# A change to a kernel

A Trainium2 kernel in raw Bass. Each change is traced through the code before it is run; then its result is given, and at the end why.

## The inputs

From the reference program:

~~~python
kernel_name = 'mk_xattn_ffn_d2_seqx_r4_1a9d7b'
~~~

The reference program's inputs, by name, type and shape:

~~~text
x: float32 [4, 512, 512]
ctx_1024: float32 [4, 512, 256]
L0_xattn_in_proj_w: float32 [512, 256]
L0_xattn_conv_w: float32 [512, 4]
L0_xattn_conv_b: float32 [512]
L0_xattn_x_proj_w: float32 [48, 512]
L0_xattn_dt_proj_w: float32 [512, 16]
L0_xattn_dt_proj_b: float32 [512]
L0_xattn_A_log: float32 [512, 16]
L0_xattn_D: float32 [512]
L0_ffn_gate_weight: float32 [64, 512]
L0_ffn_gate_up_proj: float32 [64, 384, 512]
L0_ffn_down_proj: float32 [64, 512, 192]
L0_ffn_similarity: float32 [64, 64]
L1_xattn_Wq: float32 [512, 2048]
L1_xattn_Wk: float32 [256, 2048]
L1_xattn_Wv: float32 [256, 2048]
L1_xattn_Wo: float32 [2048, 512]
L1_xattn_gq: float32 [128]
L1_xattn_gk: float32 [128]
L1_ffn_w1: float32 [2048, 512]
L1_ffn_w2: float32 [512, 2048]
~~~

## The kernel

This version passes the check below. Parts that the changes do not touch are left out, as marked.

~~~python
import concourse.bass as bass
from concourse import mybir
from contextlib import ExitStack
FP32 = mybir.dt.float32
F32R = mybir.dt.float32r
BF16 = mybir.dt.bfloat16
I32 = mybir.dt.int32
U32 = mybir.dt.uint32
ALU = mybir.AluOpType
ACT = mybir.ActivationFunctionType
AX = mybir.AxisListType
P = 128
BATCH, SEQ, DM = 4, 512, 512
ST = SEQ // P
NT = BATCH * ST
EPS = 1e-5
CD = 256
KC = CD // P
DI = 512
EC = DI // P
DS = 16
DR = 16
TAPS = 4
G = 2
NG = DS // G
NE, TOPK, SELK, THRESH = 64, 8, 4, 0.5
FI = 192
KD = DM // P
# ... lines 29 to 35 stand in the diff
EARLY = 26
KVS = BATCH * (SEQ // P) * (NH * HD // DM)
DF = 2048
KF = DF // P
FN = DM * DF // P
MAGIC = 1.5 * 2.0 ** 23
QMAX = 127.0
# ... lines 43 to 46 left out
def wait(eng, sem, value):
    if not isinstance(value, int) or value > 0:
        eng.wait_ge(sem, value)
# ... lines 50 to 53 left out
def kv_product(pe, out, m, s):
    b, t, hg = kv_step(s)
    n = 0
    for k in range(KC):
        for x, w in ((0, 0), (0, 1), (1, 0)):
            mm = pe.matmul(out, m.ctx_t[:, b, x, k, t * P:(t + 1) * P], m.w_kv[w][:, k, hg * DM:(hg + 1) * DM],
                           start=n == 0, stop=n == 3 * KC - 1)
            n += 1
    return mm
def send(pool, m, n):
    k, t = n // NT, n % NT
    return pool.indirect_dma_start(m.rows_dram, bass.IndirectOffsetOnAxis(ap=m.pos[:, k, t:t + 1], axis=0),
                                   m.xn[:, t, :], None)
class Pipe:
    def __init__(self, nc, ctx):
        self.nc, self.ctx = nc, ctx
    def sb(self, name, shape, dt=FP32):
        return self.ctx.enter_context(self.nc.sbuf_tensor(name, shape, dt))
    def ps(self, name, shape, dt=FP32):
        return self.ctx.enter_context(self.nc.psum_tensor(name, shape, dt))
    def sem(self, name):
        return self.nc.alloc_semaphore(name)
def make_constants(nc, c):
    const_made = c.const_made
    with nc.Block() as block:
        @block.gpsimd
        def _(pool):
            pool.memset(c.ident[:, :], 0.0).then_inc(const_made, 1)
            pool.memset(c.power[:, :], -0.5)
            pool.wait_ge(const_made, 1)
            pool.affine_select(out=c.ident[:, :], in_=c.ident[:, :], compare_op=ALU.not_equal, fill=1.0,
# ... lines 85 to 115 left out
            pool.tensor_tensor(out=c.rstd[:, first:NT], in0=vare[:, first:NT], in1=c.power[:, first:NT],
                               op=ALU.pow).then_inc(rooted, 1)
def state_space(nc, c, m, d):
    with ExitStack() as ctx:
        p = Pipe(nc, ctx)
        block = ctx.enter_context(nc.Block())
# ... lines 122 to 128 stand in the diff
        conv_w = p.sb("conv_w", [P, EC, TAPS])
        conv_b, dt_b, d_skip = p.sb("conv_b", [P, EC]), p.sb("dt_b", [P, EC]), p.sb("d_skip", [P, EC])
        a_log, a_neg = p.sb("a_log", [P, EC * DS]), p.sb("a_neg", [P, EC * DS])
# ... lines 132 to 153 stand in the diff
        v_made, mag_made, pos_made = p.sem("v_made"), p.sem("mag_made"), p.sem("pos_made")
        exp_made, log_made, den_made = p.sem("exp_made"), p.sem("log_made"), p.sem("den_made")
        rest_made, both_made = p.sem("rest_made"), p.sem("both_made")
        sum_made, neg_made = p.sem("sum_made"), p.sem("minus_made")
        w_in_loaded, conv_loaded = p.sem("w_in_loaded"), p.sem("conv_loaded")
# ... lines 159 to 168 stand in the diff
            b, s = q // STEPS, q % STEPS
            return b, s, b * EC + s // PAIR * 2 + s % 2
# ... lines 171 to 176 stand in the diff
            return x_pad[:, ec, TAPS - 1:]
        @block.sync
# ... lines 179 to 196 stand in the diff
                             zeros[:, :].rearrange("p (a n) -> p a n", a=1).broadcast_to([P, n, DM])).then_inc(filled, 16)
            sp.dma_start(w_in[:, :, :], d["in_proj"].rearrange("(c p) e -> p c e", p=P)).then_inc(w_in_loaded, 16)
            load_ctx(0)
            sp.dma_start(conv_w[:, :, :], d["conv_w"].rearrange("(c p) k -> p c k", p=P)).then_inc(conv_loaded, 16)
            sp.dma_start(w_x[:, :, :], d["x_proj"].rearrange("(c p) e -> p c e", p=P)).then_inc(small_loaded, 16)
            sp.dma_start(w_dt[:, :], d["dt_proj"]).then_inc(small_loaded, 16)
# ... lines 203 to 206 left out
            sp.dma_start(a_log[:, :].rearrange("p (c n) -> p c n", n=DS),
                         d["a_log"].rearrange("(c p) n -> p c n", p=P)).then_inc(small_loaded, 16)
            sp.dma_start(c.X[:, :, :], d["x"].rearrange("(t p) n -> p t n", p=P)).then_inc(x_loaded, 16)
            load_ctx(1)
            store_bc(0)
            sp.wait_ge(ready, 1)
            fills = 0
            for g in range(GROUPS):
# ... lines 215 to 227 stand in the diff
                        fills += 1
            sp.wait_ge(filled, 16 * fills)
# ... lines 230 to 238 stand in the diff
                for k in range(TAPS):
                    mm = pe.matmul(out[:, :], conv_diag[:, ec * TAPS + k, :], x_pad[:, ec, k:k + SEQ],
                                   start=k == 0, stop=k == TAPS - 1)
                mm.then_inc(conv_done, 1)
            def project_u(b, out):
                pe.wait_ge(u_made, b * EC + EC)
                for ec in range(EC):
                    mm = pe.matmul(out[0:DR + 2 * DS, :], w_x[:, ec, :], u[:, b % 2, ec, :], start=ec == 0, stop=ec == EC - 1)
                mm.then_inc(dbc_made, 1)
# ... lines 248 to 250 left out
            def turn(n, out):
                b, ec = n // EC, n % EC
                pe.wait_ge(x_loaded, 16)
                pe.matmul(out[:, :].rearrange("p (j l) -> p j l", j=ST), c.ident[:, :],
                          c.X[:, b * ST:(b + 1) * ST, ec * P:(ec + 1) * P], start=True, stop=False)
                pe.wait_ge(y_gated, n + 1)
                for j in range(ST):
                    tr = pe.matmul(out[:, j * P:(j + 1) * P], gated[:, n % 2, j * P:(j + 1) * P], c.ident[:, :],
                                   start=False, stop=j == ST - 1)
                tr.then_inc(y_turned, 1)
            def sum_up(b, ec, out):
# ... lines 262 to 265 left out
                pe.matmul(out[:, :], c.ident[:, :], log_part(ec), start=True, stop=False)
                pe.matmul(out[:, :], c.ident[:, :], mag[:, ec, :], start=False, stop=False)
                pe.matmul(out[:, :], minus[:, :], den[:, ec, :], start=False, stop=False)
                pe.matmul(out[:, :], c.ident[:, :], pos[:, ec, :], start=False, stop=True).then_inc(sum_made, 1)
# ... lines 270 to 275 left out
            def also(b, s):
                nb, n = b + 1, b * EC
                nn = nb * EC
                more = nb < BATCH
# ... lines 280 to 337 left out
                if s == 27:
                    pe.wait_ge(pos_made, nn + 4)
                    sum_up(nb, 1, bank[1])
                if s == 29:
                    emptied(nn)
                    sum_up(nb, 2, bank[0])
# ... lines 344 to 349 stand in the diff
            pe.wait_ge(diag_made, 1)
            for ec in range(EC):
                pe.wait_ge(x_copied, ec + 1)
                convolve(ec, first_bank[ec])
            pe.wait_ge(small_loaded, 96)
            project_u(0, bank[0])
            for ec in range(EC):
                project_dt(0, ec, first_bank[ec])
            for q in range(BATCH * STEPS):
                b, s, n = block_of(q)
                e, r = s % 2, s % PAIR
                if r == e:
                    if n < 2:
                        emptied(EC - 1)
# ... lines 364 to 373 stand in the diff
            last = BATCH * EC
            pe.wait_ge(x_added, last - 2)
            turn(last - 2, bank[1])
            turn(last - 1, bank[0])
        @block.scalar
        def _(act):
            def keep_x(b, ec, out):
                act.wait_ge(x_made, b * EC + ec + 1)
                act.wait_ge(delta_made, (b - 1) * EC + ec + 1)
                act.activation(x_pad[:, ec, TAPS - 1:], out[:, :], ACT.Copy).then_inc(x_copied, 1)
            def keep_dbc(b, out):
# ... lines 385 to 387 left out
                act.activation(dbc[:, :], out[0:DR + 2 * DS, :], ACT.Copy).then_inc(dbc_copied, 1)
# ... lines 389 to 424 left out
            def decays(q):
                b, s, n = block_of(q)
                act.wait_ge(delta_made, n + 1)
                wait(act, scanned, q - 1)
                for g in range(G):
                    i = n % EC * DS + s % PAIR // 2 * G + g
                    e = act.activation(decay[q % 2][:, g * SEQ + 1:(g + 1) * SEQ], slot(delta, n)[:, 1:], ACT.Exp,
                                       scale=a_neg[:, i:i + 1])
                e.then_inc(decay_made, 1)
            def also(b, s):
# ... lines 435 to 452 left out
                if nb == BATCH:
# ... lines 454 to 493 left out
            for q in range(BATCH * STEPS):
# ... lines 495 to 498 left out
                also(q // STEPS, q % STEPS)
            last = BATCH * EC
# ... lines 501 to 503 left out
        def _(pool):
            def waits(sem, value):
                if value > 0:
                    pool_waits(pool, c, sem, value)
            def after_sums(b, s):
                n = (b + 1) * EC
                if b == 0 and s < 4:
                    waits((both_made, rest_made, delta_made, du_made)[s], 4)
                if b > 0 and s == 0:
                    waits(du_made, b * EC + 4)
                if b < 0 or b + 1 == BATCH:
                    return
                if s in (26, 30):
                    waits(den_made, n + (s - 26) // 2 + 2)
                if s in (28, 29, 31):
                    waits(du_made, n + (28, 29, 31).index(s) + 1)
# ... lines 520 to 536 stand in the diff
            def keep_x_first(ec, out):
                dve.wait_ge(x_made, ec + 1)
                dve.tensor_copy(x_pad[:, ec, TAPS - 1:], out[:, :]).then_inc(x_copied, 1)
            def keep_dbc_first(out):
                dve.wait_ge(dbc_made, 1)
                dve.tensor_copy(dbc[:, :], out[0:DR + 2 * DS, :]).then_inc(dbc_copied, 1)
            def boths(ecs):
                for ec in ecs:
# ... lines 545 to 566 left out
            def make_du(b, ec, out):
# ... lines 568 to 571 left out
                wait(dve, input_made, (b - 1) * STEPS)
                dve.tensor_tensor(out=slot(du, n), in0=out[:, :], in1=slot(u, n), op=ALU.mult).then_inc(du_made, 1)
            def dens(b, ecs):
                for ec in ecs:
                    dve.wait_ge(exp_made, b * EC + ec + 1)
                    dve.tensor_scalar(out=den[:, ec, :], in0=mag[:, ec, :], scalar1=1.0, scalar2=-1.0,
                                      op0=ALU.add, op1=ALU.add).then_inc(den_made, 1)
# ... lines 579 to 596 stand in the diff
                wait(dve, y_turned, n - 1)
                dve.tensor_tensor(out=gated[:, n % 2, :], in0=ps_y[n % 2][:, :], in1=gate[:, n % EC, :], op=ALU.mult)\
                    .then_inc(y_gated, 1)
            def also(b, s):
                n, nb = b * EC, b + 1
                if b == 0 and s == 0:
                    dens(0, (2, 3))
# ... lines 604 to 615 left out
                if s == PAIR - 1:
                    apply_gate(n)
                if s == PAIR:
                    apply_gate(n + 1)
                if nb == BATCH:
# ... lines 621 to 634 left out
            for i in range(2):
                edge = dve.memset(decay[i][:, :].rearrange("p (g l) -> p g l", g=G)[:, :, 0:1], 0.0)
            edge.then_inc(ready, 1)
            dve.wait_ge(conv_loaded, 16)
            for i in range(EC * TAPS):
                diag = dve.tensor_scalar(out=conv_diag[:, i, :], in0=c.ident[:, :],
# ... lines 641 to 643 left out
            for ec in range(EC):
                dve.tensor_scalar(out=d_diag[:, ec, :], in0=c.ident[:, :], scalar1=d_skip[:, ec:ec + 1],
                                  scalar2=None, op0=ALU.mult)
            dve.tensor_scalar(out=minus[:, :], in0=c.ident[:, :], scalar1=-1.0, scalar2=None, op0=ALU.mult)\
# ... lines 648 to 665 left out
            dens(0, (0, 1))
            boths((0, 1))
            rests((0, 1))
            deltas((0, 1))
            dus((0, 1))
            scan(0)
# ... lines 672 to 678 stand in the diff
def router_logits(nc, c, m, d):
    with ExitStack() as ctx:
        p = Pipe(nc, ctx)
        block = ctx.enter_context(nc.Block())
        w_gate = m.w_gate
        xn_t = p.sb("xn_t", [P, 2, KD, P])
# ... lines 685 to 692 left out
        pieces = [(m.raw_wv[:, k, :], [m.w_kv[h][:, k, :] for h in range(2)], m.wv_here) for k in range(KC)]
        pieces += [(m.raw_ctx[:, b, :], [flat(m.ctx_t[:, b, h, :, :]) for h in range(2)], m.ctx_here)
                   for b in range(BATCH)]
        @block.gpsimd
        def _(pool):
            for i, (src, out, here) in enumerate(pieces):
                pool_waits(pool, c, kv_high, i + 1)
                pool.tensor_tensor(out=out[1], in0=src, in1=out[0], op=ALU.subtract)
# ... lines 701 to 709 left out
        def _(pe):
            pe.wait_ge(m.gate_loaded, 16)
            for t in range(NT + 1):
                if t < NT:
# ... lines 714 to 716 left out
                    for k in range(KD):
                        tr = pe.transpose(ps_xt[t % 2][:, k * P:(k + 1) * P], m.xn[:, t, k * P:(k + 1) * P],
                                          c.ident[:, :])
                    tr.then_inc(xn_turned, 1)
                if t >= 1:
# ... lines 722 to 725 left out
                    for k in range(KD):
                        mm = pe.matmul(ps_l[s % 2][:, :], xn_t[:, s % 2, k, :], w_gate[:, k, :],
                                       start=k == 0, stop=k == KD - 1)
                    mm.then_inc(logits_made, 1)
        @block.scalar
        def _(act):
            def high(src, out, here):
                act.wait_ge(here, 16)
                act.activation(out[0], src, ACT.Copy).then_inc(kv_high, 1)
# ... lines 735 to 744 left out
def route(nc, c, m, d):
    with ExitStack() as ctx:
# ... lines 747 to 752 left out
        before = p.sb("before", [P, P], BF16)
# ... lines 754 to 832 left out
        def _(dve):
# ... lines 834 to 838 left out
            def spread(x, last=NE):
                return x.rearrange("p (a b) -> p a b", b=1).broadcast_to([x.shape[0], x.shape[1], last])
# ... lines 841 to 892 left out
            dve.tensor_copy(map_b[:, :], map_col[:, :].broadcast_to([NE, P])).then_inc(mapped, 1)
            dve.wait_ge(map_spread, 1)
            link(dve.tensor_copy(map_row[:, :], ps_map[:, :]))
            map_all = map_row[:, :].rearrange("p (a e) -> p a e", a=1).broadcast_to([P, NT, NE])
# ... lines 897 to 915 left out
            base_all = base[:, :].rearrange("p (a e) -> p a e", a=1).broadcast_to([P, H, NE])
# ... lines 917 to 919 left out
            link(dve.tensor_tensor(out=lt[:, :, :],
                                   in0=end[:, :].rearrange("p (a e) -> p a e", a=1).broadcast_to([P, 2, NE]),
# ... lines 922 to 949 left out
        def _(pe):
# ... lines 951 to 957 left out
            for t in range(NT):
# ... lines 959 to 961 left out
                mm = pe.matmul(ps_sc[:, :], second[:, t, :], ones[:, 0:1], **st)
            mm.then_inc(counted, 1)
            values(16, 18)
            pe.wait_ge(mapped, 1)
            pe.matmul(ps_map[:, :], map_b[:, :], c.ident[0:NE, 0:NE], start=True, stop=True).then_inc(map_spread, 1)
# ... lines 967 to 976 left out
            for h in range(2):
                mm = pe.matmul(ps_te[:, h * P:(h + 1) * P], te[:, h:h + 1], c.ident[:, :], start=True, stop=True)
            mm.then_inc(te_turned, 1)
            values(37, KVS)
def dispatch(nc, c, m, d):
    with ExitStack() as ctx:
        p = Pipe(nc, ctx)
        block = ctx.enter_context(nc.Block())
        KB = 8
        G4, NG4 = ST, BATCH
# ... lines 987 to 1033 left out
        def _(pe):
            pe.sem_inc(k_turned, G4)
            def product(hg, s, n):
                pe.wait_ge(k_kept, s + 1)
                pe.wait_ge(raw_low, hg + 1)
                b, t, i = n // ST, n % ST, 0
                for k in range(KC):
                    for x, w in ((0, 0), (0, 1), (1, 0)):
                        mm = pe.matmul(ps_k[n % KB][:, :], m.ctx_t[:, b, x, k, t * P:(t + 1) * P],
                                       m.w_kv[w][:, k, bass.ds(hg * DM, DM)], start=i == 0, stop=i == 3 * KC - 1)
                        i += 1
                mm.then_inc(k_made, 1)
            def turn(hg, s, n):
                pe.wait_ge(k_normed, s + 1)
                for h in range(ST):
                    tr = pe.transpose(ps_k[n % KB][:, h * P:(h + 1) * P], k_n[:, n % G4, h * P:(h + 1) * P],
                                      c.ident[:, :])
                tr.then_inc(k_turned, 1)
            rolled(pe, product, turn)
# ... lines 1053 to 1079 left out
        def _(dve):
# ... lines 1081 to 1083 left out
            def root(hg, g):
# ... lines 1085 to 1101 left out
                assert done[0] == ROOT_STEPS
# ... lines 1103 to 1110 left out
            with dve.Fori(0, ST) as hg:
                for g in range(NG4):
# ... lines 1113 to 1119 left out
                    for s, n in steps(hg, g):
                        dve.wait_ge(k_turned, s + 1)
                        dve.tensor_tensor(out=by_head(k_n[:, n % G4, :]), in0=by_head(ps_k[n % KB][:, :]),
                                          in1=rs[:, g % 2, n % G4 * ST:(n % G4 + 1) * ST]
                                          .rearrange("p (h n) -> p h n", n=1).broadcast_to([P, ST, HD]),
                                          op=ALU.mult).then_inc(k_normed, 1)
def experts(nc, c, m, d):
    with ExitStack() as ctx:
# ... lines 1128 to 1179 left out
        def pairs(eng):
            return eng.value_load(m.table[0:1, T_PAIRS:T_PAIRS + 1], min_val=NE // 2, max_val=MAXT // 2)
        @block.gpsimd
        def _(pool):
# ... lines 1184 to 1189 left out
            def expert(e4, slot, first=False, last=False):
                e = e4 * WS + slot
                if not first:
                    done = pool.value_load(m.table[0:1, bass.ds(e4 * WS + (T_END + slot - WS), 1)], min_val=1,
                                           max_val=MAXT)
# ... lines 1195 to 1206 left out
            def load_heads(kind, j):
                if kind == "w_q":
# ... lines 1209 to 1215 left out
            def split_heads(kind, j, n, following):
# ... lines 1217 to 1226 left out
                for h in range(2):
                    to = (m.wq_dram[bass.ds(j * 2 + h, 1), :, :, :, :].rearrange("a p x k n -> (a p) (x k n)")
                          if kind == "w_q" else
# ... lines 1230 to 1254 left out
        def _(sp):
            np = pairs(sp)
            def load(i, par):
                sp.dma_start(rows[par][:, :], m.rows_dram[bass.ds(i * P, P), :]).then_inc(rows_loaded[par], 16)
# ... lines 1259 to 1265 left out
            def store(i, par):
                sp.wait_ge(y_made, i + 3)
                sp.dma_start(m.y_dram[bass.ds(i * P, P), :], y[par][:, :]).then_inc(y_stored[par], 16)
# ... lines 1269 to 1281 left out
        def _(pe):
            for s in (gu_made, hid_turned, out_made):
                pe.sem_inc(s, 2)
            def turn_rows(i, j, par, first=False):
                pe.wait_ge(rows_loaded[par], j * 16 + 16)
                pe.wait_ge(rows_low, i + 1)
                for k in range(KD):
                    tr = pe.transpose(ps_x[par][:, k * P:(k + 1) * P], rows[par][:, k * P:(k + 1) * P],
                                      c.ident[:, :])
                tr.then_inc(rows_turned, 1)
            def gate_up(i, par, e, slot):
# ... lines 1293 to 1296 left out
                for k in range(KD):
                    for x, w in ((0, 0), (0, 1), (1, 0)):
                        mm = pe.matmul(ps_gu[par][:, :], rows_t[par][x][:, k, :],
# ... lines 1300 to 1302 left out
                mm.then_inc(gu_made, 1)
            def turn_hidden(i, par):
                pe.wait_ge(hid_made, i + 3)
                pe.wait_ge(hid_t_made, i + 1)
                for k in range(2):
                    tr = pe.transpose(ps_h[par][:, k * P:(k + 1) * P],
                                      hid[par][:, k * FI // 2:(k + 1) * FI // 2], c.ident[:, :])
                tr.then_inc(hid_turned, 1)
            def down(i, par, e, slot):
# ... lines 1312 to 1314 left out
                for k in range(2):
                    mm = pe.matmul(ps_o[par][:, :], hid_t[par][:, k, :],
                                   w_dn[:, ds1(slot), k, :].rearrange("p a f -> p (a f)"),
                                   start=k == 0, stop=k == 1)
                mm.then_inc(out_made, 1)
# ... lines 1320 to 1335 left out
        def _(act):
# ... lines 1337 to 1346 left out
            def load_ff(n):
# ... lines 1348 to 1351 left out
                src, parts = ff_chunk(n)
                to = raw_ff[:, n % RS, :]
                act.dma_start(to.rearrange("p (k n) -> p k n", k=parts) if parts else to, src)\
# ... lines 1355 to 1369 left out
            def ternary(j, par):
# ... lines 1371 to 1380 left out
                if j == NC + 5 and par == 0:
                    act.wait_ge(sums_stored, 16)
                    act.dma_start(every[:, :], m.sums_dram.broadcast_to([P, 2 * P])).then_inc(every_loaded, 16)
# ... lines 1384 to 1478 left out
def attention(nc, c, m, d):
    with ExitStack() as ctx:
# ... lines 1481 to 1484 left out
        NPP = BATCH * NH // U
        NU = BATCH * NH
# ... lines 1487 to 1490 left out
        def halves(name, shape):
            return p.sb(name + "_high", shape, F32R), p.sb(name + "_low", shape, F32R)
# ... lines 1493 to 1517 left out
        ps_o, ps_y = p.ps("ps_o", [P, SEQ]), p.ps("ps_yo", [P, DM])
# ... lines 1519 to 1535 left out
        def arriving(u, i):
            b, n = u // NH, u % NH * 3 + i
            if b + 1 >= BATCH or not 0 <= n < PER:
                return None
            return b * PER + n, (b + 1) * ST + n // TOPK, n % TOPK
        def token_tile(u, lag):
            b, k = u // NH, u % NH - lag
            if b + 1 >= BATCH or k not in STATS:
# ... lines 1544 to 1547 left out
        last_banks = [ps_y, ps_s[0], ps_s[1], ps_p[0]]
# ... lines 1549 to 1585 left out
        def _(pe):
            def product(out, terms):
                n = 3 * len(terms)
                i = 0
                for lhs, rhs in terms:
                    for a, b in ((0, 0), (0, 1), (1, 0)):
                        mm = pe.matmul(out, lhs[a], rhs[b], start=i == 0, stop=i == n - 1)
                        i += 1
                return mm
# ... lines 1595 to 1598 left out
            def q_product(pp, k):
# ... lines 1600 to 1604 left out
                product(ps_q[:, :], [((w_q[:, par, 0, i, :], w_q[:, par, 1, i, :]), (moving(b, 0, i), moving(b, 1, i)))
                                     for i in range(KD)]).then_inc(q_made, 1)
            def q_sums(pp, k):
# ... lines 1608 to 1610 left out
                for t in range(ST):
                    mm = pe.matmul(ps_b[:, t:t + 1], q_sq[:, t * P:(t + 1) * P], ones[:, 0:1], start=True, stop=True)
                mm.then_inc(qsum_made, 1)
            def scores(pp, k, qt):
# ... lines 1615 to 1620 left out
                product(ps_s[qt % 2][:, :], [(both(q_t, lambda x: x[:, par, qt * P:(qt + 1) * P]),
                                              both(k_t, lambda x: x[:, par, :]))]).then_inc(s_made, 1)
            def turn(pp, k, qt):
# ... lines 1624 to 1626 left out
                for kt in range(ST):
                    tr = pe.transpose(ps_p[qt % 2][:, kt * P:(kt + 1) * P], prob[:, qt, kt * P:(kt + 1) * P],
                                      c.ident[:, :])
                tr.then_inc(p_turned, 1)
            def value(pp, k):
# ... lines 1632 to 1635 left out
                product(ps_o[:, :], [(both(v_s, lambda x: x[:, par, kt * P:(kt + 1) * P]),
                                      both(prob_t, lambda x: x[:, kt, :])) for kt in range(ST)])\
                    .then_inc(pv_made, 1)
            def output(pp, grp, t, bank=ps_y):
# ... lines 1640 to 1643 left out
                wait(pe, y_added, g * ST + t if bank is ps_y else 0)
                wait(pe, t_low, tokens_turned[0])
                product(bank[:, :], [(both(o_t, lambda x: x[:, grp, h, t * P:(t + 1) * P]),
# ... lines 1647 to 1649 left out
            def turn_token(pp, k):
                u = pp * U + k
                tok = token_tile(u, 2)
                if tok:
# ... lines 1654 to 1656 left out
                    for i in range(KD):
                        tr = pe.transpose(ps_y[:, i * P:(i + 1) * P], xn[:, i * P:(i + 1) * P], c.ident[:, :])
# ... lines 1659 to 1662 left out
            def prologue(pe):
                for t in range(ST):
                    pe.wait_ge(f_normed, t + 1)
                    for i in range(KD):
                        tr = pe.transpose(first_banks[t][:, i * P:(i + 1) * P], prob[:, t, i * P:(i + 1) * P],
                                          c.ident[:, :])
# ... lines 1669 to 1700 left out
        def _(act):
# ... lines 1702 to 1747 left out
            def token_part(pp, k):
                tok = token_tile(pp * U + k, 2)
                if tok:
# ... lines 1751 to 1753 left out
                    copy(x_part(tok[1], 0), ps_y[:, :].rearrange("p (k l) -> p k l", k=KD), t_high)
# ... lines 1755 to 1782 left out
        def _(pool):
            def waits(sem, value):
                pool_waits(pool, c, sem, value)
            def k_part(pp, k):
                u, par = pp * U + k, k % 2
                waits(k_high, u + 1)
                pool.tensor_tensor(out=k_t[1][:, par, :], in0=raw_k[:, par, :], in1=k_t[0][:, par, :],
                                   op=ALU.subtract).then_inc(k_low, 1)
            def v_part(pp, k):
                u, par = pp * U + k, k % 2
                waits(v_high, u + 1)
                pool.tensor_tensor(out=v_s[1][:, par, :], in0=raw_v[:, par, :], in1=v_s[0][:, par, :],
                                   op=ALU.subtract).then_inc(v_low, 1)
            def q_root(pp, k):
                u = pp * U + k
                waits(q_mean, u + 1)
                pool.tensor_tensor(out=q_rs[:, k % 2, :], in0=q_ms[:, :], in1=c.power[:, 0:ST], op=ALU.pow)\
                    .then_inc(q_rooted, 1)
            def normalize(pp, k, qt):
                u = pp * U + k
                waits(rden_made, u * 2 + qt // 2 + 1)
                pool.tensor_scalar(out=prob[:, qt, :], in0=prob[:, qt, :], scalar1=rden[:, qt:qt + 1], scalar2=1.0,
                                   op0=ALU.mult, op1=ALU.mult).then_inc(p_normed, 1)
            def gather(pp, k, i):
                piece = arriving(pp * U + k, i)
                if piece:
                    g, t, kk = piece
                    wait(pool, added, g - RING + 1)
                    pool.indirect_dma_start(got[:, g % RING, :], None, m.y_dram,
                                            bass.IndirectOffsetOnAxis(ap=m.pos[:, kk, t:t + 1], axis=0))\
                        .then_inc(arrived[g % RING], 16)
            def token_root(pp, k):
                tok = token_tile(pp * U + k, 1)
                if tok:
                    waits(t_eps, tok[0] + 1)
                    pool.tensor_tensor(out=c.rstd[:, tok[1]:tok[1] + 1], in0=vare[:, :], in1=c.power[:, 0:1],
                                       op=ALU.pow).then_inc(t_rooted, 1)
            def ended_root(pp, k):
                b, k = (pp * U + k) // NH - 1, (pp * U + k) % NH - HG
                if b >= 0 and k == ST + 1:
                    waits(e_eps, b + 1)
                    pool.tensor_tensor(out=c.rstd[:, b * ST:(b + 1) * ST], in0=f_vare[:, :], in1=c.power[:, 0:ST],
                                       op=ALU.pow).then_inc(e_rooted, 1)
            def prologue(pool):
                def root(t):
                    waits(f_eps, t + 1)
                    pool.tensor_tensor(out=c.rstd[:, t:t + 1], in0=f_vare[:, t:t + 1], in1=c.power[:, 0:1],
                                       op=ALU.pow).then_inc(f_rooted, 1)
                for t in range(ST):
                    for k in range(TOPK):
                        if t >= 2:
                            pool.wait_ge(f_added, (t - 2) * TOPK + k + 1)
                        pool.indirect_dma_start(first_slot(t, k), None, m.y_dram,
# ... lines 1836 to 1863 left out
        def _(dve):
# ... lines 1865 to 1902 left out
            def add(pp, grp, t, bank=ps_y):
# ... lines 1904 to 1956 left out
            def token_part(pp, k):
                tok = token_tile(pp * U + k, 2)
                if tok:
                    n, t = tok
                    low(x_part(t, 1), ps_y[:, :].rearrange("p (k l) -> p k l", k=KD), x_part(t, 0), t_high, n + 1, t_low)
# ... lines 1962 to 2032 left out
def feed_forward(nc, c, m):
    with ExitStack() as ctx:
        p = Pipe(nc, ctx)
        block = ctx.enter_context(nc.Block())
        ident = p.sb("ident_b", [P, P], BF16)
# ... lines 2038 to 2047 left out
        ps_y = p.ps("ps_fy", [P, DM])
# ... lines 2049 to 2062 left out
        def _(pe):
            def turn_x(t, par):
                pe.wait_ge(xq_made, t + 1)
                wait(pe, xq_kept, t)
                for k in range(KD):
                    tr = pe.transpose(ps_x[:, k * P:(k + 1) * P], xq[par][:, k * P:(k + 1) * P], ident[:, :])
                tr.then_inc(xq_turned, 1)
            def up(t, par):
                pe.wait_ge(xq_kept, t + 1)
                for n in range(4):
                    wait(pe, gelu_made, t * 4 + n - 3)
                    for k in range(KD):
                        mm = pe.matmul(ps_h[n][:, :], xq_t[par][:, k, :], m.w1q[:, k, n * SEQ:(n + 1) * SEQ],
                                       start=k == 0, stop=k == KD - 1)
                    mm.then_inc(h_made, 1)
            def turn_h(t, par):
                for i in range(2):
                    pe.wait_ge((hq_made, hq_half_made)[i], t + 1)
                    wait(pe, hq_kept, t * 2 + i - 1)
                    for k in range(8):
                        tr = pe.transpose(ps_t[i][:, k * P:(k + 1) * P],
                                          hq[par][:, (i * 8 + k) * P:(i * 8 + k + 1) * P], ident[:, :])
                    tr.then_inc(hq_turned, 1)
            def down(t, par):
# ... lines 2087 to 2089 left out
                for k in range(KF):
                    if k % 8 == 0:
                        pe.wait_ge(hq_kept, t * 2 + k // 8 + 1)
                    mm = pe.matmul(ps_y[:, :], hq_t[:, k, :], m.w2q[:, k, :], start=k == 0, stop=k == KF - 1)
                mm.then_inc(y_made, 1)
# ... lines 2095 to 2135 left out
        def _(dve):
# ... lines 2137 to 2171 left out
            def add(t, par):
                dve.wait_ge(y_made, t + 1)
                x = c.X[:, ds1(t), :].rearrange("p a l -> p (a l)")
                dve.scalar_tensor_tensor(out=x, in0=ps_y[:, :], scalar=stat[:, t % 4, 5:6], in1=x,
# ... lines 2176 to 2180 left out
            dve.tensor_copy(ident[:, :], c.ident[:, :]).then_inc(ident_made, 1)
# ... lines 2182 to 2185 left out
def program(nc, d, out, stages=STAGES):
    with ExitStack() as ctx:
# ... lines 2188 to 2190 left out
        c.ident = p.sb("ident", [P, P])
        c.power = p.sb("power", [P, P])
        c.rstd = p.sb("rstd", [P, NT])
        c.nbias = p.sb("nbias", [P, NT])
        c.w_step = p.sb("w_step", [P, 2])
        c.ternary_dram = [nc.dram_tensor(f"ternary{i}_dram", [P, FN], BF16, kind="Internal").ap() for i in range(2)]
        c.pool_passed = nc.alloc_semaphore("pool_passed")
        c.const_made = nc.alloc_semaphore("const_made")
# ... lines 2199 to 2207 stand in the diff
            scratch = lambda name, shape, dt=FP32: nc.dram_tensor(name, shape, dt, kind="Internal").ap()
            m.sums_dram = scratch("sums_dram", [1, 2 * P])
            m.k_dram = scratch("k_dram", [BATCH, ST, ST, P, DM])
            m.v_dram = scratch("v_dram", [BATCH, ST, ST, P, DM])
            m.wq_dram = scratch("wq_dram", [NH, P, 2, KD, HD])
            m.wo_dram = scratch("wo_dram", [NH, P, 2, DM])
# ... lines 2214 to 2218 left out
            with nc.cleanup_on_exit():
                with ExitStack() as first:
# ... lines 2221 to 2225 left out
                    m.ctx_t = q.sb("kv_ctx", [P, BATCH, 2, KC, SEQ], F32R)
                    m.w_kv = [q.sb(f"kv_w{i}", [P, KC, NH * HD], F32R) for i in range(2)]
                    with ExitStack() as raws:
                        q = Pipe(nc, raws)
                        m.raw_wv = q.sb("raw_wv", [P, KC, NH * HD])
                        m.raw_ctx = q.sb("raw_ctx", [P, BATCH, KC * SEQ])
                        m.wv_here, m.ctx_here = q.sem("wv_here"), q.sem("ctx_here")
                        m.w_gate, m.gate_loaded = q.sb("w_gate", [P, KD, NE]), q.sem("gate_loaded")
                        norm_statistics(nc, c, "n1", [
# ... lines 2235 to 2237 left out
                            (m.raw_ctx[:, :, :].rearrange("p b (k l) -> p (b k) l", k=KC),
                             d["ctx_t"].rearrange("(b k p) l -> p (b k) l", p=P, k=KC), m.ctx_here)])
                        router_logits(nc, c, m, d)
                    q = Pipe(nc, first)
                    m.raw_wk, m.wk_here, m.sent = q.sb("raw_wk", [P, KC, NH * HD]), q.sem("wk_here"), q.sem("sent")
# ... lines 2243 to 2249 left out
        if stages >= 4:
# ... lines 2251 to 2255 left out
            norm_statistics(nc, c, "n3", loads, first=(BATCH - 1) * ST)
# ... lines 2257 to 2265 left out
def kernel(x, ctx_1024, L0_xattn_in_proj_w, L0_xattn_conv_w, L0_xattn_conv_b, L0_xattn_x_proj_w,
# ... lines 2267 to 2273 left out
    arrays = {
        "x": A(x).reshape(BATCH * SEQ, DM),
        "ctx_t": A(ctx_1024).transpose(0, 2, 1).reshape(BATCH * CD, SEQ),
# ... lines 2277 to 2295 left out
    d = {k: nc.dram_tensor("in_" + k, v.shape, mybir.dt.from_np(v.dtype), kind="ExternalInput").ap()
         for k, v in arrays.items()}
    out = nc.dram_tensor("out", (BATCH * SEQ, DM), FP32, kind="ExternalOutput").ap()
    program(nc, d, out)
    r = run(nc, [{"in_" + k: v for k, v in arrays.items()}], core_ids=[0])
    return r.results[0]["out"].reshape(BATCH, SEQ, DM)
~~~

## The check

Each version is built for the chip and then run in the instruction-level simulator with its race detector on. The run must end, and the outputs must be finite and agree with the reference within bounds. A version can fail by a data race, a semaphore race, a deadlock, NaN or inf, wrong values, a read of memory that it has not written, or a refusal by the build. The simulator fills memory that was never written with NaN and refuses most reads of bytes that still belong to an earlier tile. The race detector takes semaphore waits and drains, with what follows from them, as order. Queue order serves between TensorE's matmuls and transposes, except in the row-tile case below; on another engine it does not order a compute instruction's write after an earlier compute instruction's read, whatever the distance. It also counts as data races, when nothing orders them, two engines on one PSUM bank and 32-partition quadrant, reads included; two matmuls from different row tiles of one tiling mode into one bank and quadrant; and two Pool instructions in which different Q7 cores both read or both write the same 16 partitions, the cores being counted from each operand's start partition. A wait on an engine's compute instruction covers its earlier compute instructions. Most reads of SBUF or PSUM bytes last written under another tensor's name are refused, padding included.

## Change 1, to the kernel above

~~~diff
--- before.py
+++ after.py
@@ -29,7 +29,6 @@
 WS = 4
 MAXT = BATCH * SEQ * TOPK // P + NE
 MINT = BATCH * SEQ * TOPK // P
-FILLS, FILL, FILL_Y = BATCH * NG // 2 - 1, 14, 5
 T_END, T_PAIRS = P, P + NE
 EB = (NE - 1).bit_length()
 NH, HD = 16, 128
@@ -122,7 +121,8 @@
         STEPS = EC * NG
         PAIR = 2 * NG
         GROUPS = BATCH * STEPS // 2
-        BR = 3
+        B_RING, C_RING, U_RING, S_RING = 3, 4, 3, 4
+        HELPED = (1, 4, 7, 10, 13)
         w_in = p.sb("w_in", [P, KC, DI])
         w_x = p.sb("w_x", [P, EC, DR + 2 * DS])
         w_dt = p.sb("w_dt", [DR, DI])
@@ -132,22 +132,22 @@
         d_diag, minus = p.sb("d_diag", [P, EC, P]), p.sb("minus", [P, P])
         zero2, zeros = p.sb("zero2", [P, 2]), p.sb("zeros", [P, DM])
         conv_diag = p.sb("conv_diag", [P, EC * TAPS, P])
-        ctx_t = p.sb("ctx_t", [P, 2, KC, SEQ])
+        ctx_t = p.sb("ctx_t", [P, KC, SEQ])
         x_pad = p.sb("x_pad", [P, EC, SEQ + TAPS - 1])
         dbc = p.sb("dbc", [DR + 2 * DS, SEQ])
         pos, mag, den = p.sb("pos", [P, EC, SEQ]), p.sb("mag", [P, EC, SEQ]), p.sb("den", [P, EC, SEQ])
         u, delta, du = p.sb("u", [P, 2, EC, SEQ]), p.sb("delta", [P, 2, EC, SEQ]), p.sb("du", [P, 2, EC, SEQ])
         bn6, bn2, vare = p.sb("n0_bn6", [P, NT, 6]), p.sb("n0_bn2", [P, NT, 2]), p.sb("n0_vare", [P, NT])
-        bc = p.sb("bc", [P, BR, 2, G, SEQ])
-        b_u = p.sb("b_u", [P, 2, G, SEQ])
-        state, c_state = p.sb("state", [P, 2, G * SEQ]), p.sb("c_state", [P, 2, G, SEQ])
+        b_row, c_row = p.sb("b_row", [P, B_RING, G, SEQ]), p.sb("c_row", [P, C_RING, G, SEQ])
+        b_u = p.sb("b_u", [P, U_RING, G, SEQ])
+        state = p.sb("state", [P, S_RING, G * SEQ])
         gate, gated = p.sb("gate", [P, EC, SEQ]), p.sb("gated", [P, 2, SEQ])
         decay = [p.ps(f"ps_decay{i}", [P, G * SEQ]) for i in range(2)]
         ps_y = [p.ps(f"ps_y{i}", [P, SEQ]) for i in range(2)]
         bank = [p.ps(f"ps_a{i}", [P, SEQ]) for i in range(2)]
         first_bank = [bank[0], bank[1], ps_y[0], ps_y[1]]
         x_loaded, small_loaded, filled = p.sem("x_loaded"), p.sem("small_loaded"), p.sem("filled")
-        ctx_loaded = [p.sem("ctx_loaded0"), p.sem("ctx_loaded1")]
+        ctx_loaded = p.sem("ctx_loaded")
         x_made, x_copied, diag_made = p.sem("x_made"), p.sem("x_copied"), p.sem("diag_made")
         conv_done, u_made = p.sem("conv_done"), p.sem("u_made")
         dbc_made, dbc_copied, dbc_stored = p.sem("dbc_made"), p.sem("dbc_copied"), p.sem("dbc_stored")
@@ -159,10 +159,12 @@
         delta_made, du_made, a_exp = p.sem("delta_made"), p.sem("du_made"), p.sem("a_exp")
         n_stats, n_aggregated, n_eps, n_rooted = (p.sem(x) for x in ("n0_stats", "n0_aggregated", "n0_eps", "n0_rooted"))
         normed = p.sem("n0_made")
-        bc_loaded = [p.sem(f"bc_loaded{i}") for i in range(BR)]
+        b_loaded = [p.sem(f"b_loaded{i}") for i in range(B_RING)]
+        c_loaded = [p.sem(f"c_loaded{i}") for i in range(C_RING)]
         ready = p.sem("ssm_ready")
         decay_made, input_made = p.sem("decay_made"), p.sem("input_made")
         scanned, product_made, product_used = p.sem("scanned"), p.sem("product_made"), p.sem("product_used")
+        help_made, help_used = p.sem("help_made"), p.sem("help_used")
         gate_made, y_summed, y_gated = p.sem("gate_made"), p.sem("y_summed"), p.sem("y_gated")
         y_turned, x_added = p.sem("y_turned"), p.sem("x_added")
         def block_of(q):
@@ -171,6 +173,14 @@
         def group_of(q):
             b, s = q // STEPS, q % STEPS
             return b * (STEPS // 2) + s // 2
+        def helped(q):
+            return q % PAIR in HELPED
+        def by_pool(q):
+            return sum(map(helped, range(q)))
+        def by_vector(q):
+            return max(q, 0) - by_pool(q)
+        def rows_of(x, q):
+            return x[:, q % S_RING, :].rearrange("p (g l) -> p g l", g=G)
         def slot(x, n):
             return x[:, n // EC % 2, n % EC, :]
         def log_part(ec):
@@ -179,18 +189,25 @@
         def _(sp):
             col = lambda v: v.rearrange("(c p) -> p c", p=P)
             def load_ctx(b):
-                sp.dma_start(ctx_t[:, b % 2, :, :], d["ctx_t"][b * CD:(b + 1) * CD, :].rearrange("(k p) l -> p k l", p=P))\
-                    .then_inc(ctx_loaded[b % 2], 16)
+                wait(sp, x_made, b * EC)
+                sp.dma_start(ctx_t[:, :, :], d["ctx_t"][b * CD:(b + 1) * CD, :].rearrange("(k p) l -> p k l", p=P))\
+                    .then_inc(ctx_loaded, 16)
             def store_bc(b):
                 sp.wait_ge(dbc_copied, b + 1)
                 sp.dma_start(m.bc_dram[b, :, :], dbc[DR:DR + 2 * DS, :]).then_inc(dbc_stored, 16)
-            def load_bc(g):
+            def spread_rows(g, n):
                 b, ng = g // (STEPS // 2), g % NG
-                wait(sp, product_made, 2 * (g - BR + 1))
-                for n in range(2):
-                    src = m.bc_dram[b:b + 1, n * DS + ng * G:n * DS + (ng + 1) * G, :]\
-                        .rearrange("a n l -> a (n l)").broadcast_to([P, G * SEQ])
-                    sp.dma_start(bc[:, g % BR, n, :, :].rearrange("p g l -> p (g l)"), src).then_inc(bc_loaded[g % BR], 16)
+                return m.bc_dram[b:b + 1, n * DS + ng * G:n * DS + (ng + 1) * G, :]\
+                    .rearrange("a n l -> a (n l)").broadcast_to([P, G * SEQ])
+            def load_b(g):
+                wait(sp, input_made, 2 * (g - B_RING + 1))
+                sp.dma_start(b_row[:, g % B_RING, :, :].rearrange("p g l -> p (g l)"), spread_rows(g, 0))\
+                    .then_inc(b_loaded[g % B_RING], 16)
+            def load_c(g):
+                wait(sp, product_made, by_vector(2 * (g - C_RING + 1)))
+                wait(sp, help_made, by_pool(2 * (g - C_RING + 1)))
+                sp.dma_start(c_row[:, g % C_RING, :, :].rearrange("p g l -> p (g l)"), spread_rows(g, 1))\
+                    .then_inc(c_loaded[g % C_RING], 16)
             def fill(dram, first, last):
                 n = last - first
                 sp.dma_start(dram[first * P:last * P, :].rearrange("(t p) n -> p t n", p=P),
@@ -215,13 +232,13 @@
                 b, r = g // (STEPS // 2), g % (STEPS // 2)
                 if r == 0:
                     sp.wait_ge(dbc_stored, (b + 1) * 16)
-                load_bc(g)
+                load_b(g)
+                load_c(g)
                 if r == 4 and b + 2 < BATCH:
-                    sp.wait_ge(x_made, (b + 1) * EC)
                     load_ctx(b + 2)
                 if r == 12 and b + 1 < BATCH:
                     store_bc(b + 1)
-                for dram, skip, n in ((m.rows_dram, 0, FILLS * FILL), (m.y_dram, MINT, FILLS * FILL_Y)):
+                for dram, skip, n in ((m.rows_dram, 0, MAXT + 2), (m.y_dram, MINT, MAXT + 2 - MINT)):
                     first, last = g * n // GROUPS, (g + 1) * n // GROUPS
                     if last > first:
                         fill(dram, skip + first, skip + last)
@@ -230,9 +247,9 @@
         @block.tensor
         def _(pe):
             def project(b, ec, out):
-                pe.wait_ge(ctx_loaded[b % 2], b // 2 * 16 + 16)
+                pe.wait_ge(ctx_loaded, b * 16 + 16)
                 for k in range(KC):
-                    mm = pe.matmul(out[:, :], w_in[:, k, ec * P:(ec + 1) * P], ctx_t[:, b % 2, k, :],
+                    mm = pe.matmul(out[:, :], w_in[:, k, ec * P:(ec + 1) * P], ctx_t[:, k, :],
                                    start=k == 0, stop=k == KC - 1)
                 mm.then_inc(x_made, 1)
             def convolve(ec, out):
@@ -344,6 +361,10 @@
                 if s == 30:
                     emptied(nn + 1)
                     sum_up(nb, 3, bank[1])
+            def add_up(q):
+                for g in range(G):
+                    mm = pe.matmul(ps_y[q % 2][:, :], c.ident[:, :], rows_of(state, q)[:, g, :], start=False, stop=False)
+                return mm
             pe.wait_ge(w_in_loaded, 16)
             for ec in range(EC):
                 project(0, ec, first_bank[ec])
@@ -364,10 +385,12 @@
                     else:
                         pe.wait_ge(y_gated, n - 1)
                     pe.matmul(ps_y[e][:, :], d_diag[:, n % EC, :], slot(u, n), start=True, stop=False)
-                pe.wait_ge(product_made, q + 1)
-                for g in range(G):
-                    mm = pe.matmul(ps_y[e][:, :], c.ident[:, :], c_state[:, q % 2, g, :], start=False, stop=False)
-                mm.then_inc(product_used, 1)
+                if helped(q - 1):
+                    pe.wait_ge(help_made, by_pool(q))
+                    add_up(q - 1).then_inc(help_used, 1)
+                if not helped(q):
+                    pe.wait_ge(product_made, by_vector(q + 1))
+                    add_up(q).then_inc(product_used, 1)
                 if r >= PAIR - 2:
                     pe.matmul(ps_y[e][:, 0:2], c.ident[:, :], zero2[:, :], start=False, stop=True).then_inc(y_summed, 1)
                 also(b, s)
@@ -520,17 +543,24 @@
             def input_product(q):
                 b, s, n = block_of(q)
                 g = group_of(q)
-                waits(bc_loaded[g % BR], g // BR * 32 + 32)
+                waits(b_loaded[g % B_RING], g // B_RING * 16 + 16)
                 waits(du_made, n + 1)
-                waits(scanned, q - 1)
-                waits(product_made, q - 2)
+                waits(scanned, q - U_RING + 1)
                 after_sums((q - 3) // STEPS, (q - 3) % STEPS)
-                pool.tensor_tensor(out=b_u[:, q % 2, :, :],
+                pool.tensor_tensor(out=b_u[:, q % U_RING, :, :],
                                    in0=slot(du, n).rearrange("p (a l) -> p a l", a=1).broadcast_to([P, G, SEQ]),
-                                   in1=bc[:, g % BR, 0, :, :], op=ALU.mult).then_inc(input_made, 1)
+                                   in1=b_row[:, g % B_RING, :, :], op=ALU.mult).then_inc(input_made, 1)
+            def help_product(q):
+                g = group_of(q)
+                waits(c_loaded[g % C_RING], g // C_RING * 16 + 16)
+                waits(scanned, q + 1)
+                pool.tensor_tensor(out=rows_of(state, q), in0=rows_of(state, q), in1=c_row[:, g % C_RING, :, :],
+                                   op=ALU.mult).then_inc(help_made, 1)
             waits(n_eps, 1)
             pool.tensor_tensor(out=c.rstd[:, :], in0=vare[:, :], in1=c.power[:, 0:NT], op=ALU.pow).then_inc(n_rooted, 1)
             for q in range(BATCH * STEPS):
+                if helped(q - 3):
+                    help_product(q - 3)
                 input_product(q)
         @block.vector
         def _(dve):
@@ -579,18 +609,19 @@
             def scan(q):
                 dve.wait_ge(decay_made, q + 1)
                 dve.wait_ge(input_made, q + 1)
-                wait(dve, product_made, q - 1)
-                dve.tensor_tensor_scan(state[:, q % 2, :], decay[q % 2][:, :],
-                                       b_u[:, q % 2, :, :].rearrange("p g l -> p (g l)"),
+                if helped(q - S_RING):
+                    dve.wait_ge(help_used, by_pool(q - S_RING + 1))
+                else:
+                    wait(dve, product_used, by_vector(q - S_RING + 1))
+                dve.tensor_tensor_scan(state[:, q % S_RING, :], decay[q % 2][:, :],
+                                       b_u[:, q % U_RING, :, :].rearrange("p g l -> p (g l)"),
                                        0.0, ALU.mult, ALU.add).then_inc(scanned, 1)
             def product(q):
                 g = group_of(q)
-                dve.wait_ge(bc_loaded[g % BR], g // BR * 32 + 32)
+                dve.wait_ge(c_loaded[g % C_RING], g // C_RING * 16 + 16)
                 dve.wait_ge(scanned, q + 1)
-                wait(dve, product_used, q - 1)
-                dve.tensor_tensor(out=c_state[:, q % 2, :, :],
-                                  in0=state[:, q % 2, :].rearrange("p (g l) -> p g l", g=G),
-                                  in1=bc[:, g % BR, 1, :, :], op=ALU.mult).then_inc(product_made, 1)
+                dve.tensor_tensor(out=rows_of(state, q), in0=rows_of(state, q), in1=c_row[:, g % C_RING, :, :],
+                                  op=ALU.mult).then_inc(product_made, 1)
             def apply_gate(n):
                 dve.wait_ge(y_summed, n + 1)
                 dve.wait_ge(gate_made, n + 1)
@@ -672,7 +703,8 @@
             for q in range(BATCH * STEPS):
                 if q + 1 < BATCH * STEPS:
                     scan(q + 1)
-                product(q)
+                if not helped(q):
+                    product(q)
                 also(q // STEPS, q % STEPS)
             apply_gate(BATCH * EC - 2)
             apply_gate(BATCH * EC - 1)
@@ -2199,9 +2231,8 @@
         make_constants(nc, c)
         with nc.cleanup_on_exit():
             m = Holder()
-            m.rows_dram = nc.dram_tensor("rows_dram", [FILLS * FILL * P, DM], FP32, kind="Internal").ap()
-            m.y_dram = nc.dram_tensor("y_dram", [(MINT + FILLS * FILL_Y) * P, DM], FP32, kind="Internal").ap()
-            assert min(m.rows_dram.shape[0], m.y_dram.shape[0]) >= (MAXT + 2) * P
+            m.rows_dram = nc.dram_tensor("rows_dram", [(MAXT + 2) * P, DM], FP32, kind="Internal").ap()
+            m.y_dram = nc.dram_tensor("y_dram", [(MAXT + 2) * P, DM], FP32, kind="Internal").ap()
             m.bc_dram = nc.dram_tensor("bc_dram", [BATCH, 2 * DS, SEQ], FP32, kind="Internal").ap()
             state_space(nc, c, m, d)
         if stages >= 2:
~~~

### Trace

1. The hunks in order.
 - FILLS, FILL and FILL_Y go. BR becomes B_RING 3, C_RING 4, U_RING 3, S_RING 4 and HELPED (1,4,7,10,13).
 - ctx_t drops to one slot. bc splits into b_row and c_row, b_u gets three slots, state gets four, and c_state goes.
 - ctx_loaded becomes a single semaphore. b_loaded, c_loaded, help_made and help_used are new.
 - The helpers helped, by_pool, by_vector and rows_of are new.
 - The SP loads and fills are rewritten.
 - PE project reads the single ctx_t. add_up reads state, with help_made and product_made as its waits.
 - Pool input_product changes its waits, and help_product is added to its loop.
 - DVE scan and product work in the state ring, and product is skipped on helped steps.
 - rows_dram and y_dram are sized (MAXT + 2) * P.

2. Space per partition. ctx_t goes from 8 KiB to 4. bc was 3*2*2*512*4 = 24 KiB, while b_row 12 plus c_row 16 make 28. b_u goes from 8 to 12, state from 8 to 16, and c_state's 8 goes. The sum moves from 56 to 60 KiB. Growth is 4 KiB, but the full total cannot be formed because other allocations are left out.

3. ctx_t with one slot. load_ctx(1) waits x_made >= 4, the four projections of batch 0. load_ctx(2) is issued at g with b = 0, r = 4 and waits x_made >= 8. load_ctx(3) waits 12. Each load follows the last reader of the previous batch, and PE waits b * 16 + 16. Could two loads be in flight on ctx_loaded? load_ctx(1) needs x_made 4, which follows PE's wait for 16, so each increment group ends before the next starts. SP blocks on x_made 4 early; PE needs only w_in and load 0, both issued earlier. This closes.

4. Fills. rows_dram gets (MAXT + 2) tiles: MAXT = 4*512*8//128 + 64 = 192, so 194. y_dram gets 66 tiles from MINT = 128, ending at 194. With GROUPS = 64, the last last equals n. Both tensors have 194 tiles, so no fill runs out of bounds.

5. b_row. load_b(3) waits input_made >= 2, meaning q = 0 and 1 have read group 0 in slot 0. Pool waits g // 3 * 16 + 16, one DMA per slot at a time. This closes.

6. b_u. input_product(3) writes slot 0 and waits scanned >= 1, after scan(0) has read it. This closes.

7. Scan over the state ring. scan(4) follows step 0, which is not helped: wait product_used >= by_vector(1) = 1. scan(5) follows step 1: help_used >= by_pool(2) = 1. At q = 1, helped(-3) tests -3 % 16 = 13, which is in HELPED, so the wait is help_used >= by_pool(-2) = 0 and passes. The negative argument -3 therefore counts as helped here, harmlessly.

8. PE. At q = 0, helped(-1) tests 15, false. At q = 2, PE waits help_made >= by_pool(2) = 1, runs add_up(1), then waits product_made >= by_vector(3) = 2. Steps 14 and 15 are not helped, so ps_y closes after step 13 is added at q = 14. In PE's order the accumulation is complete.

9. Pool loop. The question is whether the negative argument is harmless here as well. The lines are `for q in range(BATCH * STEPS): if helped(q - 3): help_product(q - 3)`. At q = 0 the test is `-3 % PAIR` = 13, in HELPED, so help_product(-3) is emitted. q = 1 gives 14 and q = 2 gives 15, both false.
 group_of(-3): b = -1, s = 29, g = -16 + 14 = -2. The c_loaded wait is on slot 2 with value -2 // 4 * 16 + 16 = 0, which `if value > 0` drops. The scanned wait has value -2 and is dropped too. The only preceding wait is waits(n_eps, 1), with the c.rstd instruction after it.

10. What that instruction reads: rows_of(state, -3) is state slot -3 % 4 = 1, and c_row slot 2. The first writer of state slot 1 is scan(1), which waits input_made >= 2. Those increments come from input_product(0) and (1), issued after this instruction on Pool. No printed line writes state earlier; the printed DVE memset covers only decay. So the instruction reads state bytes never written, on every schedule. c_row slot 2 is filled by load_c(2), whose waits have value 0, so that DMA is also unordered with this read.

11. Do the NaNs reach an output? scan(1) later overwrites all of state slot 1, so this product itself does not spread. It does increment help_made once too many.

12. Consequence for the counts. At q = 2 PE's help_made >= 1 can be met by the stray increment, before help_product(1), which Pool issues at q = 4. Its matmul read of state slot 1 is then unordered with Pool's in-place write: a race. At the tail, helped step 125 would need q = 128, and the loop ends at 127, so that product is never made. The total still reaches 40, so nothing hangs, but step 125 enters the sum without C.

13. Operands of the new products. Pool and DVE both work SBUF to SBUF in fp32 with the same start partitions, and neither operand is in PSUM. They are legal.

14. Weighing. The stray Pool instruction at q = 0 reads unwritten state before any scan can run, certain on every schedule. The c_row slot 2 race, the PE against Pool race and the missing product of step 125 also stand. The c_row race may be noted near the same moment, and which report comes first depends on timing. The forecast is a failure by a read of memory that was never written, with a data race as the nearest alternative.

Verdict before the run: it reads memory that it has not written, or goes out of bounds (chance of passing: 3 in 100).

### Result

The version read memory that it had not written, or went out of bounds.

~~~text
RuntimeError: Attempt to read data for sbuf tensor state (id: 41) accessed memory that's uninitialized
~~~

## Trying a fix

Steps 9, 10 and 12 found it: the unwritten `state` bytes are slot 1, read by `help_product(-3)`. The repair must reject negative steps and make step 125's product; a lag of 2 reaches it at `q` = 127. The guard in `helped` also covers `scan`.

~~~diff
--- before.py
+++ after.py
@@ -175,5 +175,5 @@
             return b * (STEPS // 2) + s // 2
         def helped(q):
-            return q % PAIR in HELPED
+            return q >= 0 and q % PAIR in HELPED
         def by_pool(q):
             return sum(map(helped, range(q)))
@@ -560,6 +560,6 @@
             pool.tensor_tensor(out=c.rstd[:, :], in0=vare[:, :], in1=c.power[:, 0:NT], op=ALU.pow).then_inc(n_rooted, 1)
             for q in range(BATCH * STEPS):
-                if helped(q - 3):
-                    help_product(q - 3)
+                if helped(q - 2):
+                    help_product(q - 2)
                 input_product(q)
         @block.vector
~~~

Pool now issues exactly 40 helped products, 1 to 125, each after its scan, so PE's counts match. `help_product(q - 2)` needs only `scan(q - 2)`, whose input Pool issued earlier, so no cycle arises. No space is added. The main risk is hidden: `load_ctx(2)` holds SP at group 4 until `x_made` is 8, and the batch 1 projections stand in left-out lines. If they come late, a deadlock shows. Chance of passing: 77 in 100.

The patched version passed the check.

The run confirms that the two hunks together clear the fault; it tested neither alone, and the patched version was not run on a chip. It is a cure. By count the lag of 2 would do by itself, since -2 and -1 give 14 and 15, outside `HELPED`; in `scan` the guard only drops a wait for 0. `help_product(q - 2)` needs more than `scan(q - 2)`: it also waits for its `c_loaded` slot. That adds no cycle, since `load_c` of its group waits only for the products of steps up to `q - 9`, which are issued earlier. Given up is one step of Pool's slack behind `scan`. By the printed lines, keeping the lag of 3 with the guard and emitting step 125 after the loop would also serve.

## Why change 1 failed

The check's rule that a read of memory never written fails decides the case. Before the change, Vector's `product(q)` made every product, for steps counted from 0, each issued after `scan(q + 1)`, or after `scan(q)` for the last step. Pool's loop held only `input_product(q)`, so no negative step reached an instruction.

A chip would be harmed. The stray product is overwritten by `scan(1)`, but its increment puts `help_made` one ahead. PE can then sum a helped step before its multiplication, and step 125 is summed without C on any schedule. This follows from the code; not run on a chip.

The trace in hindsight. The forecast was right. Step 9 decided it by evaluating the lagged predicate in Pool's loop, and step 10 followed the emitted product to its slot. Step 10's claim that nothing writes `state` earlier rested partly on left-out Vector lines. The message bears it out: it names `state` as read before it was written, though neither the slot nor the instruction; those follow from the code. The second faults of step 12, the wait met one increment early and the missing product of step 125, recount correctly: 39 real products plus the stray make 40. The patched version has neither, nor the `c_row` slot 2 race of step 10. No run of the failing version shows any of them, since it stopped at the read.

To carry over. When a loop is given a lagged call such as `helped(q - 3)`, evaluate the predicate at the negative arguments of the first trips, where Python's `%` wraps to a positive value, and check that the last lagged steps are still issued, by the loop or after it.
